# A change to a kernel

A Trainium2 kernel in raw Bass. Each change is traced through the code before it is run; then its result is given, and at the end why.

## The inputs

The reference program's inputs, by name, type and shape:

~~~text
x: float32 [3125, 256]
src: int32 [53125]
dst: int32 [53125]
edge_weight: float32 [53125]
L1_gnn_W_heads: float32 [8, 64, 256]
L1_gnn_b_heads: float32 [8, 64]
L1_gnn_a_heads: float32 [8, 128]
L1_gnn_g_heads: float32 [8, 64]
L1_gnn_beta_heads: float32 [8, 64]
L1_gnn_W_out: float32 [256, 512]
L1_gnn_b_out: float32 [256]
L1_gnn_a_out: float32 [512]
L1_gnn_g_out: float32 [256]
L1_gnn_beta_out: float32 [256]
~~~

## The kernel

This version passes the check below. Parts that the changes do not touch are left out, as marked.

~~~python
import concourse.bass as bass
from concourse import mybir
from contextlib import ExitStack
F32 = mybir.dt.float32
I32 = mybir.dt.int32
BF16 = mybir.dt.bfloat16
FP16 = mybir.dt.float16
U16 = mybir.dt.uint16
ALU = mybir.AluOpType
ACT = mybir.ActivationFunctionType
AX = mybir.AxisListType
P = 128
N = 3125
C = 256
HALF = C // 2
E = 53125
HEADS, D = 8, 64
HD = HEADS * D
T = -(-N // P)
LAST = N - (T - 1) * P
COLS = 420
FULL = E // COLS
TAIL = E - FULL * COLS
GP = 2
GROUPS = (E + T * (GP * P - 1)) // (GP * P)
CHUNKS = GROUPS * GP
QUAD = 4
QUADS = CHUNKS // QUAD
UNROLL = 4
SLOTS = UNROLL * QUAD
TILE_AT = 4
ROUNDS = CHUNKS // SLOTS
W1 = HD + HEADS
# ... lines 34 to 39 stand in the diff
RING = 2
FIELDS = 6 * P
# ... lines 42 to 44 left out
ALPHA = 0.2
GROUP = GP * P
def tiles_done(groups):
# ... lines 48 to 54 stand in the diff
def build(nc, x, src, dst, edge_weight, W_heads, b_heads, a_heads, g_heads, beta_heads,
          W_out, b_out, a_out, g_out, beta_out, out):
    ctx = ExitStack()
    with ctx:
        def sb(name, shape, dt=F32):
            return ctx.enter_context(nc.sbuf_tensor(name, shape, dt))
        def sem(name):
            return ctx.enter_context(nc.semaphore(name))
# ... lines 63 to 68 stand in the diff
        table_2 = nc.dram_tensor("table_2", (T * P, W2), F32, kind="Internal").ap()
        iota_f = sb("iota_f", [P, 512])
# ... lines 71 to 74 left out
        ident = sb("ident", [P, P])
        ident_bf = sb("ident_bf", [P, P], BF16)
        before = sb("before", [P, P])
        ones = sb("ones", [P, COLS])
        eps = sb("eps", [P, 1])
        scratch = sb("scratch", [P, 12 * HD])
# ... lines 81 to 92 stand in the diff
        def row_of(n, width=COLS):
            return scratch2[:, n * COLS:n * COLS + width]
# ... lines 95 to 101 stand in the diff
        head_mean = scratch2[:, at:at + T * HEADS].rearrange("p (t h) -> p t h", h=HEADS)
        head_var = scratch2[:, at + T * HEADS:at + 2 * T * HEADS].rearrange("p (t h) -> p t h", h=HEADS)
# ... lines 104 to 109 left out
        norm = work[:, :, 0:C]
# ... lines 111 to 120 stand in the diff
        w_part = [pairs(3 + f, BF16) for f in range(3)]
        lane = {"S": pairs(6, BF16), "D": pairs(10, BF16)}
        chunk = {"S": pairs(7, FP16), "D": pairs(11, FP16)}
        half_index = {"S": pairs(8, FP16), "D": pairs(12, FP16)}
# ... lines 125 to 134 left out
        sort_ring = sb("sort_ring", [P, BATCH * FIELDS // 2])
        def ring_field(slot, f, dt=BF16):
            a = (scratch if slot == 0 else sort_ring)[:, f * BATCH * P // 2:(f + 1) * BATCH * P // 2]
            return a.bitcast(dt).rearrange("p (j c) -> p j c", c=P)
        oh_lane = [ring_field(r, 0) for r in range(RING)]
        oh_w = [[ring_field(r, 1 + f) for f in range(3)] for r in range(RING)]
        oh_i2 = [ring_field(r, 4) for r in range(RING)]
        oh_i1 = [ring_field(r, 5, FP16) for r in range(RING)]
        s_lo = {o: sb(f"s_lo_{o}", [P, CHUNKS]) for o in "SD"}
# ... lines 144 to 146 left out
        rows_near = sb("rows_near", [P, SLOTS // 2, W1])
        rows_far = given[:, :, :].rearrange("p a c -> p (a c)")[:, 0:SLOTS // 2 * W1].rearrange("p (a c) -> p a c", c=W1)
        rows0 = rows_near[:, :, :].rearrange("p a c -> p (a c)")[:, 0:SLOTS * (HALF + 1)].rearrange("p (a c) -> p a c", c=HALF + 1)
# ... lines 150 to 169 stand in the diff
        whT = sb("whT", [P, 2, HD])
        ah = sb("ah", [P, 4 * 2 * HEADS])
# ... lines 172 to 203 left out
        col_ready = sem("col_ready")
# ... lines 205 to 210 left out
        normed = sem("normed")
# ... lines 212 to 223 stand in the diff
        z_ready = {o: sem(f"z_ready_{o}") for o in "12"}
        lrelu_ready = {o: sem(f"lrelu_ready_{o}") for o in "12"}
# ... lines 226 to 228 left out
        featT_ready = {o: sem(f"featT_ready_{o}") for o in "12"}
        dense_psum = {o: sem(f"dense_psum_{o}") for o in "12"}
        dense_dve = {o: sem(f"dense_dve_{o}") for o in "12"}
# ... lines 232 to 250 left out
        def tile_numbers(engine, o, at, n):
            return nc.values_load_multi_w_load_instructions(
                group_tile[o][0:1, bass.ds(at, n)], engines=[engine], min_val=0, max_val=T - 1,
                skip_runtime_bounds_check_because="clamped to T - 1 when made")[1]
        block = ctx.enter_context(nc.Block())
        @block.sync
        def _(sp):
# ... lines 258 to 278 left out
            sp.wait_ge(edges_sorted, 4)
            sp.dma_start(bias["1"], b_heads.rearrange("h d -> (h d)").partition_broadcast(P)).then_inc(q_gains, 16)
            sp.dma_start(bias["2"], b_out.partition_broadcast(P)).then_inc(q_gains, 16)
            sp.dma_start(gh[:, :], g_heads.rearrange("h d -> (h d)").partition_broadcast(P)).then_inc(q_gains, 16)
            sp.dma_start(betah[:, :], beta_heads.rearrange("h d -> (h d)").partition_broadcast(P)).then_inc(q_gains, 16)
            sp.dma_start(go[:, :], g_out.partition_broadcast(P)).then_inc(q_gains, 16)
            sp.dma_start(betao[:, :], beta_out.partition_broadcast(P)).then_inc(q_gains, 16)
# ... lines 286 to 292 stand in the diff
                sp.dma_start(out[t * P:t * P + n, :], final[0:n, t % 4, :]).then_inc(q_out[t % 4], 16)
            for k in range(4):
                sp.wait_ge(q_out[k], 16 * ((T + 3 - k) // 4))
        @block.gpsimd
        def _(pool):
            nc.gpsimd.iota(iota_i[:, :], pattern=[[1, 512]], base=0, channel_multiplier=0).then_inc(iota_made, 1)
# ... lines 299 to 322 stand in the diff
                ins.then_inc(pool_chain, 1)
# ... lines 324 to 335 left out
                link(g.tensor_copy(w_part[2], both(b)))
# ... lines 337 to 342 stand in the diff
            weight_parts()
            index_fields("S", 1)
            index_fields("D", 2)
            pool.wait_ge(tab_ab, 32)
            nc.gpsimd.memset(acc["D"], 0.0).then_inc(acc_zeroed, 1)
# ... lines 348 to 372 left out
            for t in range(T):
                pool.wait_ge(scaled, T + t + 1)
                nc.gpsimd.tensor_tensor(work[:, t, 0:C], work[:, t, 0:C], betao[:, :], ALU.add).then_inc(offset_added, 1)
        @block.scalar
        def _(act):
            def place_fields(part, o, b):
                n = part * BATCHES + b
                act.wait_ge(lane_ready, n + 1)
                for j in range(BATCH):
# ... lines 382 to 393 stand in the diff
                                     ACT.Relu, bias=nbias[:, bass.ds(t, 1)], scale=rstd[:, bass.ds(t, 1)]).then_inc(normed, 1)
# ... lines 395 to 411 left out
            def evacuate_features(o, t, nk):
                act.wait_ge(featT_psum[o], t + 1)
                if t >= 2:
                    act.wait_ge(dense_psum[o], t - 1)
                nc.scalar.copy(featT[:, t % 2, 0:nk], bank[t % 2][:, 0:nk]).then_inc(featT_ready[o], 1)
            def block_features(n):
                act.wait_ge(featT_psum["1"], n + 1)
# ... lines 419 to 425 stand in the diff
                    block_features(n - 2)
                if 0 <= n - 1 < len(BLOCKS):
# ... lines 428 to 435 left out
            for o, phase in (("S", 0), ("D", 1)):
                for q in range(QUADS):
                    scale_rows(o, phase, q)
                    part, po, h, b = part_beside(phase, q)
# ... lines 440 to 443 left out
            for q in range(QUADS, QUADS + 5):
# ... lines 445 to 489 stand in the diff
                if n >= 2:
                    act.wait_ge(z_done, n - 1)
                nc.scalar.activation(e, y, ACT.Relu, scale=-1.0).then_inc(act_chain, 1)
                act.wait_ge(act_chain, n + 1)
                nc.scalar.activation(e, e, ACT.Exp, scale=-1.0).then_inc(exp_ready, 1)
# ... lines 495 to 518 left out
        def _(pe):
# ... lines 520 to 553 left out
            def place(part, h, b):
# ... lines 555 to 559 left out
                for j in range(BATCH):
# ... lines 561 to 565 left out
                    last = nc.tensor.matmul(bank[2][:, at:to], oh_i2[n % RING][:, j, :], chunks, start=start, stop=stop)
                last.then_inc(col_free, 1)
            def sum_rows(o, phase, q):
                pe.wait_ge(oh_ready[o], q + 1)
                for k in range(QUAD):
                    c = q * QUAD + k
                    g, slot = c // GP, c % SLOTS
# ... lines 573 to 579 stand in the diff
                place(0, 0, b)
                if b == 14:
                    prefix(1)
            def block_dense(n):
                pe.wait_ge(featT_ready["1"], n + 1)
                for t in BLOCKS[n]:
                    at = (t - BLOCKS[n].start) * C
# ... lines 587 to 591 left out
                    for k in range(2):
                        last = nc.tensor.matmul(scores1(t), featT[:, n % 2, at + k * P:at + (k + 1) * P], ahT[:, k, :],
                                                start=(k == 0), stop=(k == 1))
# ... lines 595 to 606 stand in the diff
                if 0 <= n - 1 < len(BLOCKS):
# ... lines 608 to 610 left out
            for o, phase in (("S", 0), ("D", 1)):
                for q in range(QUADS):
                    sum_rows(o, phase, q)
                    part, po, h, b = part_beside(phase, q)
# ... lines 615 to 620 left out
            def dense_2():
                for t in range(T + 1):
# ... lines 623 to 629 left out
                    if t >= 1:
                        u = t - 1
                        pe.wait_ge(featT_ready["2"], u + 1)
                        if u >= 2:
                            pe.wait_ge(dense_dve["2"], u - 1)
                        for k in range(4):
                            last = nc.tensor.matmul(bank[2 + u % 2][:, 0:C + 2], featT[:, u % 2, k * P:(k + 1) * P], woT[:, k, :],
                                                    start=(k == 0), stop=(k == 3))
# ... lines 638 to 690 stand in the diff
            pe.wait_ge(dense_dve["2"], T)
            attend("2")
        @block.vector
        def _(dve):
# ... lines 695 to 717 left out
            v.tensor_copy(iota_chunk[:, :], iota_i[:, 0:CHUNKS])
            v.tensor_scalar(ident[:, :], iota_f[:, 0:P], row_f[:, :], None, ALU.is_equal)
# ... lines 720 to 726 stand in the diff
            def tile_statistics(t):
                v.bn_stats(stats[:, bass.ds(t, 1), :].rearrange("p t c -> p (t c)"),
                           xs[:, bass.ds(t, 1), :].rearrange("p t c -> p (t c)")).then_inc(stats_ready, 1)
# ... lines 730 to 777 left out
            def chunks_and_lanes(o, n, last):
# ... lines 779 to 786 left out
                dve.wait_ge(tiles_in_row, n + 1)
# ... lines 788 to 798 stand in the diff
                v.tensor_tensor(two(oh_lane[slot]), across(iota_lane[:, :], P), along(lane[o], P), ALU.is_equal).then_inc(lane_ready, 1)
                v.tensor_tensor(two(oh_chunk[slot][:, :, 0:width]), across(iota_chunk[:, CUT[h]:CUT[h + 1]], width),
                                along(chunk[o], width), ALU.is_equal)
# ... lines 802 to 808 stand in the diff
                dve.wait_ge(col_free, RING + (part + 1) * BATCHES)
# ... lines 810 to 812 left out
                v.tensor_copy(s_w[o][:, at:to], bank[0][:, at:to])
# ... lines 814 to 820 stand in the diff
                                ALU.is_equal).then_inc(oh_ready[o], 1)
            def add_group(o, acc, tile, g, psum, banks):
                dve.wait_ge(sum_free[o], g + banks)
# ... lines 824 to 842 stand in the diff
                        if b == BATCHES - 1:
# ... lines 844 to 865 left out
            for b in range(BATCHES):
# ... lines 867 to 878 left out
                if 17 <= b < 17 + T:
                    last = rank_tile_again(b - 17, T)
                if b == 16 + T:
                    link(last)
# ... lines 883 to 888 stand in the diff
            layer0("S", 0, lambda q: None)
            dve.wait_ge(acc_zeroed, 2)
            def dense(o, width, ns, s_src, landed, t):
# ... lines 892 to 902 stand in the diff
                degrees("D", a, b)
# ... lines 904 to 908 left out
            def beside_rows(q):
                if q == 56:
                    dve.wait_ge(sum_free["S"], GROUPS + SUMS0)
# ... lines 912 to 915 left out
                n = q - FIRST - 2
                if n == 0:
                    dve.wait_ge(q_gains, 16 * 6)
                if 0 <= n - 4 < len(BLOCKS):
                    for t in BLOCKS[n - 4]:
                        dense("1", HD, HEADS, s_src1, tab_1, t)
                if 0 <= n - 1 < len(BLOCKS):
                    scales(n, BLOCKS[n - 1].start, BLOCKS[n - 1].stop)
# ... lines 924 to 926 left out
            for n in range(4):
                beside_rows(QUADS + 2 + n)
# ... lines 929 to 935 stand in the diff
                link(v.tensor_tensor(rest[0], s_src[:, :, :], part[0], ALU.subtract))
# ... lines 937 to 989 stand in the diff
            for t in range(T + LAG):
                if t < T:
                    link(v.tensor_reduce(head_mean[:, t, :], per_head(work[:, t, :]), AX.X, ALU.add))
                    v.tensor_scalar(head_mean[:, t, :], head_mean[:, t, :], 1.0 / D, None, ALU.mult).then_inc(head_sum, 1)
# ... lines 994 to 1002 left out
            for t in range(T + 8):
# ... lines 1004 to 1006 left out
                if 2 <= t < T + 2:
                    dve.wait_ge(gained, t - 1)
                    v.tensor_tensor(work[:, t - 2, :], work[:, t - 2, :], betah[:, :], ALU.add).then_inc(offset_added, 1)
                if 5 <= t < T + 5:
                    elu(t - 5, (t - 5) % 2, work[:, t - 5, :]).then_inc(z_done, 1)
                if t >= 8:
                    dense("2", C, 1, s_src2, tab_2, t - 8)
# ... lines 1014 to 1020 stand in the diff
                dve.wait_ge(z_done, T + t + 1)
                if t >= 4:
                    dve.wait_ge(q_out[t % 4], 16 * (t // 4))
                v.tensor_tensor(final[:, t % 4, :], y, xs[:, t, :], ALU.add).then_inc(final_ready, 1)
            for t in range(T):
                v.bn_stats(stats[:, t, :], work[:, t, 0:C]).then_inc(stats_ready, 1)
# ... lines 1027 to 1055 left out
~~~

## The check

Each version is built for the chip and then run in the instruction-level simulator with its race detector on. The run must end, and the outputs must be finite and agree with the reference within bounds. A version can fail by a data race, a semaphore race, a deadlock, NaN or inf, wrong values, a read of memory that it has not written, or a refusal by the build. The simulator fills memory that was never written with NaN and refuses most reads of bytes that still belong to an earlier tile.

## Change 1, to the kernel above

~~~diff
--- before.py
+++ after.py
@@ -34,6 +34,7 @@
 W2 = C + 1
 BATCH = 10
 BATCHES = COLS // BATCH
+ACT_COLS = 4
 CUT = (0, 14 * SLOTS, CHUNKS)
 WIDEST = max(CUT[1], CHUNKS - CUT[1])
 SPREAD = 52
@@ -48,7 +49,13 @@
     return sum(1 for t in range(T) if (E + (t + 1) * (GROUP - 1)) // GROUP <= groups)
 FIRST = next(q for q in range(QUADS) if tiles_done(2 * q + 2))
 BLOCKS = [range(tiles_done(2 * q), tiles_done(2 * q + 2)) for q in range(FIRST, QUADS)]
-SUMS0 = 6
+SUMS0 = 8
+ROWS0 = 2 * SLOTS
+ROWS2 = 2 * SLOTS
+OH_QUADS = 8
+OHT_QUADS = 4
+SUMS = 6
+AHEAD = {"oh": 6, "turn": 5, "evict": 4, "score": 3}
 assert tiles_done(GROUPS) == T and all(1 <= len(b) <= 2 for b in BLOCKS) and len(BLOCKS) < 16
 assert CHUNKS % SLOTS == 0 and CHUNKS <= 512 and P * COLS >= E and FULL < P and COLS % BATCH == 0
 assert SLOT_W <= 12 * HD and T % BLOCK == 0 and all(c % 2 == 0 for c in CUT)
@@ -63,6 +70,7 @@
         ctx.enter_context(nc.allow_non_contiguous_dma(reason="small weight vectors"))
         bank = [ctx.enter_context(nc.psum_tensor(f"bank{i}", [P, 512], F32)) for i in range(8)]
         turned = [bank[i][:, 0:QUAD * P // 2].bitcast(BF16) for i in range(2)]
+        selected = [bank[i][:, QUAD * P // 2:QUAD * P // 2 + QUAD * HEADS] for i in range(2)]
         table_a = nc.dram_tensor("table_a", (T * P, HALF), F32, kind="Internal").ap()
         table_b = nc.dram_tensor("table_b", (T * P, HALF), F32, kind="Internal").ap()
         table_1 = nc.dram_tensor("table_1", (T * P, W1), F32, kind="Internal").ap()
@@ -81,12 +89,13 @@
         def carve(at, a, b):
             return scratch[:, at:at + a * b].rearrange("p (a b) -> p a b", a=a)
         in_tile = scratch[:, 0:T * COLS // 2].bitcast(BF16).rearrange("p (t c) -> p t c", t=T)
-        msg = carve(0, 2 * QUAD, HD)
+        msg_near = carve(0, 2 * QUAD, HD)
         square = carve(0, 4, HD)
         neg_exp = carve(4 * HD, 2, HD)
         final = carve(6 * HD, 4, C)
         prep = scratch[:, T * COLS // 2:T * COLS // 2 + 2 * COLS].bitcast(I32)
-        ohT = scratch[:, 8 * HD:9 * HD].bitcast(BF16).rearrange("p (a b) -> p a b", a=2)
+        ohT = scratch[:, 8 * HD:10 * HD].bitcast(BF16).rearrange("p (a b) -> p a b", a=OHT_QUADS)
+        stage_1 = carve(0, 2, W1)
         featT = carve(10 * HD, 2, HD)
         off_by = carve(10 * HD, 2 * QUAD, P)
         scratch2 = sb("scratch2", [P, 7 * COLS])
@@ -95,7 +104,9 @@
         lo_i, tile_f, pos, pos_i = row_of(0).bitcast(I32), row_of(1), row_of(2), row_of(3).bitcast(I32)
         rank = row_of(4, 2 * COLS).rearrange("p (a c) -> p a c", a=2)
         mask_now = row_of(6).bitcast(BF16).rearrange("p (a c) -> p a c", a=2)
-        s_odd, s_node = row_of(4, WIDEST), row_of(5, WIDEST)
+        s_odd, s_node = row_of(5, WIDEST), row_of(6, WIDEST)
+        more_rows0 = scratch2[:, 0:SLOTS * (HALF + 1)].rearrange("p (a c) -> p a c", c=HALF + 1)
+        msg_far = scratch2[:, 0:QUAD * HD].rearrange("p (a c) -> p a c", c=HD)
         iota_i = row_of(2, 512).bitcast(I32)
         stage = row_of(0, 2 * W1).rearrange("p (a c) -> p a c", a=2)
         at = 2 * W1
@@ -111,10 +122,10 @@
         acc = {"S": work[:, :, C:C + HALF + 1], "D": work[:, :, 0:HALF + 1]}
         s_src1 = sb("s_src1", [P, T, HEADS])
         s_src2 = sb("s_src2", [P, T, 1])
-        s_rest = [scratch[:, 9 * HD + i * T * HEADS:9 * HD + (i + 1) * T * HEADS].rearrange("p (t h) -> p t h", h=HEADS) for i in range(2)]
         given = sb("given", [P, 15, COLS])
         nat = {"src": given[:, 0, :].bitcast(I32), "dst": given[:, 1, :].bitcast(I32)}
         nat_w = given[:, 2, :]
+        half_f = given[:, 2, :]
         def pairs(row, dt):
             return given[:, row, :].bitcast(dt).rearrange("p (c two) -> p c two", two=2)
         bits = [prep[:, 0:COLS], prep[:, COLS:2 * COLS], given[:, 14, :].bitcast(I32)]
@@ -150,20 +161,47 @@
         chunk_rows = rows_near[:, :, :].rearrange("p a c -> p (a c)")[:, SLOTS * (HALF + 1):SLOTS * (HALF + 1) + BATCH * WIDEST // 2]
         oh_chunk = [a.bitcast(BF16).rearrange("p (j c) -> p j c", c=WIDEST) for a in (scratch[:, BATCH * FIELDS // 2:SLOT_W], chunk_rows)]
         def sum0(g):
-            return bank[4 + g // 2 % 3][:, g % 2 * (HALF + 1):(g % 2 + 1) * (HALF + 1)]
+            return bank[4 + g // 2 % 4][:, g % 2 * (HALF + 1):(g % 2 + 1) * (HALF + 1)]
         def scores1(t):
-            return bank[7 if t % 2 else 1][:, 0:2 * HEADS]
-        def row_slots(a, n):
-            return (rows_near if a < SLOTS // 2 else rows_far)[:, a % (SLOTS // 2):a % (SLOTS // 2) + n, :]
+            n = next(n for n, b in enumerate(BLOCKS) if t in b)
+            return bank[n % 2][:, (t - BLOCKS[n].start) * 2 * HEADS:(t - BLOCKS[n].start + 1) * 2 * HEADS]
+        def row0(n):
+            return (rows0 if n % ROWS0 < SLOTS else more_rows0)[:, n % SLOTS, :]
+        def row_slots(o, c, n):
+            if o == "1":
+                a = c % SLOTS
+                return (rows_near if a < SLOTS // 2 else rows_far)[:, a % (SLOTS // 2):a % (SLOTS // 2) + n, :]
+            a = c % ROWS2
+            half = (rows_near[:, :, :].rearrange("p a c -> p (a c)") if a < SLOTS else
+                    given[:, :, :].rearrange("p a c -> p (a c)"))[:, 0:SLOTS * W2]
+            return half.rearrange("p (a c) -> p a c", c=W2)[:, a % SLOTS:a % SLOTS + n, :]
+        def landing(o, c):
+            if o == "1":
+                return gathered[c % SLOTS], 16 * (2 * CHUNKS // ROWS0 + c // SLOTS + 1)
+            n = c % ROWS2
+            return gathered[n], 16 * (2 * CHUNKS // ROWS0 + (ROUNDS if n < SLOTS else 0) + c // ROWS2 + 1)
         oh = sb("oh", [P, SLOTS, P])
         oh_flat = oh[:, :, :].rearrange("p a c -> p (a c)")
+        given_flat = given[:, :, :].rearrange("p a c -> p (a c)")
+        oh_more = given_flat[:, SLOTS // 2 * W1:SLOTS // 2 * W1 + SLOTS * P].rearrange("p (a c) -> p a c", c=P)
+        def oh_quad(q):
+            return (oh if q % OH_QUADS < UNROLL else oh_more)[:, q % UNROLL * QUAD:(q % UNROLL + 1) * QUAD, :]
+        def msg_quad(q):
+            return msg_far if q % 3 == 2 else msg_near[:, q % 3 * QUAD:(q % 3 + 1) * QUAD, :]
         wh = oh_flat[:, 0:4 * C].rearrange("p (k c) -> p k c", c=C)
         wo = oh_flat[:, 4 * C:4 * C + 2 * HD].rearrange("p (k c) -> p k c", c=HD)
         score = sb("score", [P, 2, QUAD * HEADS])
         lrelu = sb("lrelu", [P, 2, QUAD * HEADS])
         e_att = sb("e_att", [P, 2, QUAD * HEADS])
         gains = sort_ring[:, 0:3 * (HD + C)]
-        s_parts = sort_ring[:, 3 * (HD + C):3 * (HD + C) + 3 * T * HEADS // 2].bitcast(BF16).rearrange("p (f t h) -> p f t h", f=3, h=HEADS)
+        behind = 3 * (HD + C)
+        def after_gains(n):
+            nonlocal behind
+            behind += n
+            return sort_ring[:, behind - n:behind]
+        s_parts = after_gains(3 * T * HEADS // 2).bitcast(BF16).rearrange("p (f t h) -> p f t h", f=3, h=HEADS)
+        s_rest = [after_gains(T * HEADS).rearrange("p (t h) -> p t h", h=HEADS) for i in range(2)]
+        s_edge = after_gains(4 * QUAD * HEADS).rearrange("p (a c) -> p a c", a=4)
         gh, betah = gains[:, 0:HD], gains[:, HD:2 * HD]
         go, betao = gains[:, 2 * HD:2 * HD + C], gains[:, 2 * HD + C:2 * (HD + C)]
         bias = {"1": gains[:, 2 * (HD + C):2 * (HD + C) + HD], "2": gains[:, 2 * (HD + C) + HD:3 * (HD + C)]}
@@ -212,12 +250,13 @@
         tab_ab = sem("tab_ab")
         tab_1 = [sem(f"tab_1{i}") for i in range(2)]
         tab_2 = [sem(f"tab_2{i}") for i in range(2)]
-        gathered = [sem(f"gathered{i}") for i in range(SLOTS)]
+        gathered = [sem(f"gathered{i}") for i in range(ROWS0)]
+        rows_made = sem("rows_made")
         chunks_summed = sem("chunks_summed")
         oh_ready = {o: sem(f"oh_ready_{o}") for o in "SD12"}
         sum_ready = {o: sem(f"sum_ready_{o}") for o in "12"}
         sum_free = {o: sem(f"sum_free_{o}") for o in "SD12"}
-        ohT_psum = {o: sem(f"ohT_psum_{o}") for o in "12"}
+        turn_psum = {o: sem(f"turn_psum_{o}") for o in "12"}
         ohT_ready = {o: sem(f"ohT_ready_{o}") for o in "12"}
         ssrc_ready = {o: sem(f"ssrc_ready_{o}") for o in "12"}
         off_made = {o: sem(f"off_made_{o}") for o in "12"}
@@ -286,7 +325,7 @@
             for o, table, width, landed in (("1", table_1, W1, tab_1), ("2", table_2, W2, tab_2)):
                 for t in range(T):
                     sp.wait_ge(dense_dve[o], t + 1)
-                    sp.dma_start(table[t * P:(t + 1) * P, :], stage[:, t % 2, 0:width]).then_inc(landed[t % 2], 16)
+                    sp.dma_start(table[t * P:(t + 1) * P, :], (stage_1 if o == "1" else stage)[:, t % 2, 0:width]).then_inc(landed[t % 2], 16)
             for t in range(T):
                 n = P if t < T - 1 else LAST
                 sp.wait_ge(final_ready, t + 1)
@@ -299,24 +338,28 @@
             nc.gpsimd.iota(row_i[:, :], pattern=[[0, 1]], base=0, channel_multiplier=1).then_inc(iota_made, 1)
             nc.gpsimd.memset(xs[:, T - 1, :], 0.0).then_inc(pad_row, 1)
             nc.gpsimd.memset(work[:, :, C:HD], 0.0).then_inc(acc_zeroed, 1)
-            def gather(table, to, order, c):
+            def gather(table, to, order, c, landed):
                 nc.gpsimd.indirect_dma_start(
                     out=to, out_offset=None, in_=table[:, :],
                     in_offset=bass.IndirectOffsetOnAxis(ap=s_idx[order][:, c:c + 1], axis=0),
-                ).then_inc(gathered[c % SLOTS], 16)
+                ).then_inc(landed, 16)
             def gather_layer0(phase, order, table):
                 for c in range(CHUNKS):
                     if c in CUT:
                         pool.wait_ge(edges_sorted, phase * 2 + CUT.index(c) + 1)
-                    pool.wait_ge(chunks_summed, phase * CHUNKS + c + 1)
-                    gather(table, rows0[:, c % SLOTS, 0:HALF], order, c)
+                    n = phase * CHUNKS + c
+                    if n == SLOTS:
+                        pool.wait_ge(rows_made, 1)
+                    if n >= ROWS0:
+                        pool.wait_ge(chunks_summed, n + 1 - ROWS0)
+                    gather(table, row0(n)[:, 0:HALF], order, c, gathered[n % ROWS0])
             def gather_layer1(o, table, width):
                 for c in range(CHUNKS):
                     if c >= SLOTS and o == "1":
                         pool.wait_ge(msg_ready[o], c + 1 - SLOTS)
-                    elif c >= SLOTS:
-                        pool.wait_ge(sum_ready[o], (c - SLOTS) // GP + 1)
-                    gather(table, row_slots(c % SLOTS, 1)[:, 0, 0:width], "S", c)
+                    elif c >= ROWS2 and o == "2":
+                        pool.wait_ge(sum_ready[o], (c - ROWS2) // GP + 1)
+                    gather(table, row_slots(o, c, 1)[:, 0, 0:width], "S", c, landing(o, c)[0])
             linked = [0]
             def link(ins):
                 linked[0] += 1
@@ -337,6 +380,8 @@
             def index_fields(o, n):
                 pool.wait_ge(bits_made, n)
                 g.tensor_copy(half_index[o], both(bits[0]))
+                if o == "S":
+                    g.tensor_copy(half_f, bits[0])
                 link(g.tensor_tensor(bits[1], bits[1], bits[2], ALU.add))
                 g.tensor_scalar(odd_and_lo[o], bits[1], 1.0, None, ALU.add).then_inc(fields_made, 1)
             pool.wait_ge(q_edges["w"], 32)
@@ -382,12 +427,16 @@
                     c = b * BATCH + j
                     last = nc.scalar.activation(oh_i2[n % RING][:, j, :], oh_lane[n % RING][:, j, :], ACT.Copy,
                                                 scale=odd_and_lo[o][:, c:c + 1])
+                    if part == 0 and j < ACT_COLS:
+                        last = nc.scalar.activation(oh_i1[n % RING][:, j, :], oh_lane[n % RING][:, j, :], ACT.Copy,
+                                                    scale=half_f[:, c:c + 1])
                 last.then_inc(fields_ready, 1)
             def scale_rows(o, phase, q):
                 for k in range(QUAD):
-                    c, slot = q * QUAD + k, (q * QUAD + k) % SLOTS
-                    act.wait_ge(gathered[slot], 16 * (phase * ROUNDS + c // SLOTS + 1))
-                    nc.scalar.activation(rows0[:, slot, 0:HALF], rows0[:, slot, 0:HALF], ACT.Copy,
+                    c = q * QUAD + k
+                    n = phase * CHUNKS + c
+                    act.wait_ge(gathered[n % ROWS0], 16 * (n // ROWS0 + 1))
+                    nc.scalar.activation(row0(n)[:, 0:HALF], row0(n)[:, 0:HALF], ACT.Copy,
                                          scale=s_w[o][:, c:c + 1]).then_inc(rows_scaled, 1)
             def normalise(t):
                 nc.scalar.activation(norm[:, bass.ds(t, 1), :].rearrange("p t c -> p (t c)"), xs[:, bass.ds(t, 1), :].rearrange("p t c -> p (t c)"),
@@ -419,7 +468,7 @@
                 if n >= 2:
                     act.wait_ge(dense_psum["1"], BLOCKS[n - 2].stop)
                 w = C * len(BLOCKS[n])
-                nc.scalar.copy(featT[:, n % 2, 0:w], bank[0][:, 0:w]).then_inc(featT_ready["1"], 1)
+                nc.scalar.copy(featT[:, n % 2, 0:w], bank[n % 2][:, 0:w]).then_inc(featT_ready["1"], 1)
             def beside_rows(q):
                 n = q - FIRST - 3
                 if 0 <= n - 2 < len(BLOCKS):
@@ -445,45 +494,41 @@
                 beside_rows(q)
             def attend(o):
                 heads = HEADS if o == "1" else 1
-                def one_hots(q, u):
-                    side = u % 2 * QUAD
-                    if not isinstance(q, int) or q >= 2:
+                def one_hots(q):
+                    side = q % 2 * QUAD
+                    if q >= 2:
                         act.wait_ge(oh_ready[o], q - 1)
+                    if q >= OH_QUADS:
+                        act.wait_ge(sum_ready[o], 2 * (q - OH_QUADS) + 2)
                     for k in range(QUAD):
                         last = nc.scalar.activation(off_by[:, side + k, :], iota_f[:, 0:P], ACT.Abs, scale=-1.0,
-                                                    bias=s_lo["S"][:, bass.ds(q * QUAD + k, 1)])
+                                                    bias=s_lo["S"][:, q * QUAD + k:q * QUAD + k + 1])
                     last.then_inc(off_made[o], 1)
                     act.wait_ge(off_made[o], q + 1)
-                    nc.scalar.activation(oh[:, u % UNROLL * QUAD:(u % UNROLL + 1) * QUAD, :], off_by[:, side:side + QUAD, :], ACT.Relu,
+                    nc.scalar.activation(oh_quad(q), off_by[:, side:side + QUAD, :], ACT.Relu,
                                          scale=-1.0, bias=ones[:, 0:1]).then_inc(oh_ready[o], 1)
-                def transposed(q, u):
-                    act.wait_ge(ohT_psum[o], q + 1)
-                    nc.scalar.activation(ohT[:, u % 2, :], turned[u % 2], ACT.Copy).then_inc(ohT_ready[o], 1)
-                def weights(q, u):
+                def evict(turn, score):
+                    act.wait_ge(turn_psum[o], turn + 1)
+                    if turn < QUADS:
+                        nc.scalar.activation(ohT[:, turn % OHT_QUADS, :], turned[turn % 2], ACT.Copy).then_inc(ohT_ready[o], 1)
+                    if 0 <= score < QUADS:
+                        if score >= 4:
+                            act.wait_ge(z_ready[o], score - 3)
+                        n = QUAD * heads
+                        nc.scalar.activation(s_edge[:, score % 4, 0:n], selected[score % 2][:, 0:n], ACT.Copy).then_inc(ssrc_ready[o], 1)
+                def weights(q):
                     act.wait_ge(lrelu_ready[o], q + 1)
-                    nc.scalar.activation(e_att[:, u % 2, 0:QUAD * heads], lrelu[:, u % 2, 0:QUAD * heads], ACT.Exp,
+                    nc.scalar.activation(e_att[:, q % 2, 0:QUAD * heads], lrelu[:, q % 2, 0:QUAD * heads], ACT.Exp,
                                          scale=-1.0).then_inc(e_ready[o], 1)
-                def turn(i):
-                    for u in range(UNROLL):
-                        q = i * UNROLL + u
-                        if not isinstance(i, int) or q + 1 < QUADS:
-                            weights(i * UNROLL + (u + 1), u + 1)
-                        if not isinstance(i, int) or q + 2 < QUADS:
-                            transposed(i * UNROLL + (u + 2), u)
-                        if not isinstance(i, int) or q + 3 < QUADS:
-                            if not isinstance(i, int) or q >= 1:
-                                act.wait_ge(sum_ready[o], i * (2 * UNROLL) + 2 * u)
-                            one_hots(i * UNROLL + (u + 3), u + 3)
                 act.wait_ge(dense_psum[o], T)
-                for q in range(3):
-                    one_hots(q, q)
-                transposed(0, 0)
-                transposed(1, 1)
-                weights(0, 0)
-                turn(0)
-                for i in range(1, ROUNDS - 1):
-                    turn(i)
-                turn(ROUNDS - 1)
+                for q in range(-AHEAD["oh"], QUADS):
+                    if 0 <= q + 1 < QUADS:
+                        weights(q + 1)
+                    turn = q + AHEAD["evict"]
+                    if 0 <= turn < QUADS + AHEAD["turn"] - AHEAD["score"]:
+                        evict(turn, turn + AHEAD["score"] - AHEAD["turn"])
+                    if q + AHEAD["oh"] < QUADS:
+                        one_hots(q + AHEAD["oh"])
             def elu_exponential(n, slot, y):
                 e = neg_exp[:, slot, 0:y.shape[-1]]
                 act.wait_ge(offset_added, n + 1)
@@ -573,7 +618,7 @@
                     if k == 0:
                         pe.wait_ge(sum_free[o], g + QUAD // GP)
                     pe.wait_ge(rows_scaled, phase * CHUNKS + c + 1)
-                    nc.tensor.matmul(sum0(g), oh[:, slot, :], rows0[:, slot, :],
+                    nc.tensor.matmul(sum0(g), oh[:, slot, :], row0(phase * CHUNKS + c),
                                      start=(k % GP == 0), stop=(k % GP == GP - 1)).then_inc(chunks_summed, 1)
             pe.wait_ge(w_evac, 1)
             for b in range(BATCHES):
@@ -595,12 +640,12 @@
                     last.then_inc(dense_psum["1"], 1)
             def block_transposes(n):
                 pe.wait_ge(normed, T + BLOCKS[n].stop)
-                if n >= 1:
-                    pe.wait_ge(featT_ready["1"], n)
+                if n >= 2:
+                    pe.wait_ge(dense_dve["1"], BLOCKS[n - 2].stop)
                 for t in BLOCKS[n]:
                     at = (t - BLOCKS[n].start) * C
                     for k in range(2):
-                        last = nc.tensor.transpose(bank[0][:, at + k * P:at + (k + 1) * P], norm[:, t, k * P:(k + 1) * P], ident[:, :])
+                        last = nc.tensor.transpose(bank[n % 2][:, at + k * P:at + (k + 1) * P], norm[:, t, k * P:(k + 1) * P], ident[:, :])
                 last.then_inc(featT_psum["1"], 1)
             def beside_rows(q):
                 n = q - FIRST - 4
@@ -638,53 +683,53 @@
                         last.then_inc(dense_psum["2"], 1)
             def attend(o):
                 heads, width = (HEADS, HD) if o == "1" else (1, C)
-                def transposed(q, u):
+                def transposed(q):
                     pe.wait_ge(oh_ready[o], q + 1)
                     for k in range(QUAD):
-                        upper = oh[:, u % UNROLL * QUAD + k, :].bitcast(BF16)[:, 1:2 * P:2]
-                        last = nc.tensor.transpose(turned[u % 2][:, k * P:(k + 1) * P], upper, ident_bf[:, :])
-                    last.then_inc(ohT_psum[o], 1)
-                def source_scores(q, u, tiles):
+                        upper = oh_quad(q)[:, k, :].bitcast(BF16)[:, 1:2 * P:2]
+                        last = nc.tensor.transpose(turned[q % 2][:, k * P:(k + 1) * P], upper, ident_bf[:, :])
+                    return last
+                def source_scores(q, tiles):
                     pe.wait_ge(ohT_ready[o], q + 1)
                     if q == 0:
                         pe.wait_ge(s_split, int(o))
                     for k in range(QUAD):
                         for f in range(3):
-                            last = nc.tensor.matmul(bank[2 + u % 2][:, k * heads:(k + 1) * heads], ohT[:, u % 2, k * P:(k + 1) * P],
+                            last = nc.tensor.matmul(selected[q % 2][:, k * heads:(k + 1) * heads], ohT[:, q % OHT_QUADS, k * P:(k + 1) * P],
                                                     s_parts[:, f, bass.ds(tiles[k // 2], 1), 0:heads].rearrange("p t h -> p (t h)"),
                                                     start=(f == 0), stop=(f == 2))
-                    last.then_inc(ssrc_ready[o], 1)
-                def sums(q, u):
+                    return last
+                def sums(q):
                     for k in range(QUAD):
+                        g = q * 2 + k // GP
                         if k % GP == 0:
-                            pe.wait_ge(sum_free[o], q * 2 + (k // GP + 1))
+                            pe.wait_ge(sum_free[o], g + 1)
                         pe.wait_ge(msg_ready[o], q * QUAD + (k + 1))
-                        m = msg[:, u % 2 * QUAD + k, 0:width]
+                        m = msg_quad(q)[:, k, 0:width]
                         if o == "1":
-                            lanes, rows = oh[:, u * QUAD + k, :], m
+                            lanes, rows = oh_quad(q)[:, k, :], m
                         else:
-                            lanes, rows = m[:, 0:P], row_slots(u * QUAD + k, 1)[:, 0, 0:width]
-                        mm = nc.tensor.matmul(bank[4 + u % 2 * 2 + k // GP][:, 0:width], lanes, rows,
+                            lanes, rows = m[:, 0:P], row_slots(o, q * QUAD + k, 1)[:, 0, 0:width]
+                        mm = nc.tensor.matmul(bank[2 + g % SUMS][:, 0:width], lanes, rows,
                                               start=(k % GP == 0), stop=(k % GP == GP - 1))
                         if k % GP == GP - 1:
                             mm.then_inc(sum_ready[o], 1)
-                def turn(i):
-                    n = 2 * UNROLL if not isinstance(i, int) or i < ROUNDS - 1 else 2 * UNROLL - 2
-                    tiles = tile_numbers(mybir.EngineType.PE, "S", i * (2 * UNROLL) + (TILE_AT + 2), n)
-                    for u in range(UNROLL):
-                        q = i * UNROLL + u
-                        if not isinstance(i, int) or q + 1 < QUADS:
-                            source_scores(i * UNROLL + (u + 1), u + 1, tiles[2 * u:2 * u + 2])
-                        if not isinstance(i, int) or q + 2 < QUADS:
-                            transposed(i * UNROLL + (u + 2), u + 2)
-                        sums(q, u)
-                transposed(0, 0)
-                transposed(1, 1)
-                source_scores(0, 0, tile_numbers(mybir.EngineType.PE, "S", TILE_AT, 2))
-                turn(0)
-                for i in range(1, ROUNDS - 1):
-                    turn(i)
-                turn(ROUNDS - 1)
+                for q in range(-AHEAD["turn"], QUADS):
+                    turn, score = q + AHEAD["turn"], q + AHEAD["score"]
+                    if score >= 0 and score % 4 == 0 and score < QUADS:
+                        tiles = tile_numbers(mybir.EngineType.PE, "S", TILE_AT + 2 * score, min(8, GROUPS - 2 * score))
+                    if score < QUADS:
+                        if turn >= 2 and turn < QUADS + 2:
+                            pe.wait_ge(ohT_ready[o], turn - 1)
+                        if score >= 2:
+                            pe.wait_ge(ssrc_ready[o], score - 1)
+                        if turn < QUADS:
+                            last = transposed(turn)
+                        if score >= 0:
+                            last = source_scores(score, tiles[score % 4 * 2:score % 4 * 2 + 2])
+                        last.then_inc(turn_psum[o], 1)
+                    if q >= 0:
+                        sums(q)
             pe.wait_ge(dense_dve["1"], T)
             attend("1")
             dense_2()
@@ -720,7 +765,6 @@
             v.tensor_scalar(ident_bf[:, :], iota_f[:, 0:P], row_f[:, :], None, ALU.is_equal)
             link(v.tensor_scalar(before[:, :], iota_f[:, 0:P], row_f[:, :], None, ALU.is_gt))
             dve.sem_inc(consts_made, 1)
-            dve.sem_inc(chunks_summed, SLOTS)
             dve.sem_inc(col_free, RING)
             for o in "SD":
                 dve.sem_inc(sum_free[o], SUMS0)
@@ -788,11 +832,11 @@
                 v.tensor_copy(group_tile[o][0:1, TILE_AT:], bank[7][0:1, 2 * P:2 * P + GROUPS])
             def place_batch(part, o, h, b):
                 n, width = part * BATCHES + b, CUT[h + 1] - CUT[h]
-                slot, cols = n % RING, slice(b * BATCH, (b + 1) * BATCH)
+                slot = n % RING
                 def two(a):
                     return a.rearrange("p j (c two) -> p j c two", two=2)
-                def along(a, w):
-                    return a[:, cols, :].unsqueeze(2).to_broadcast([P, BATCH, w // 2, 2])
+                def along(a, w, skip=0):
+                    return a[:, b * BATCH + skip:(b + 1) * BATCH, :].unsqueeze(2).to_broadcast([P, BATCH - skip, w // 2, 2])
                 def across(a, w):
                     return a.rearrange("p (c two) -> p c two", two=2).unsqueeze(1).to_broadcast([P, BATCH, w // 2, 2])
                 dve.wait_ge(col_free, n + 1)
@@ -802,7 +846,9 @@
                 dve.wait_ge(lane_ready, n + 1)
                 for f in range(3):
                     v.tensor_tensor(two(oh_w[slot][f]), two(oh_lane[slot]), along(w_part[f], P), ALU.mult)
-                v.tensor_tensor(two(oh_i1[slot]), two(oh_lane[slot]), along(half_index[o], P), ALU.mult).then_inc(col_ready, 1)
+                skip = ACT_COLS if part == 0 else 0
+                v.tensor_tensor(two(oh_i1[slot][:, skip:, :]), two(oh_lane[slot][:, skip:, :]), along(half_index[o], P, skip),
+                                ALU.mult).then_inc(col_ready, 1)
             def merge(part, o, h):
                 at, to = CUT[h], CUT[h + 1]
                 odd, node = s_odd[:, 0:to - at], s_node[:, 0:to - at]
@@ -814,7 +860,9 @@
                 link(v.scalar_tensor_tensor(out=s_lo[o][:, at:to], in0=odd, scalar=-float(P), in1=node, op0=ALU.mult, op1=ALU.add))
                 dve.sem_inc(edges_sorted, 1)
             def one_hots(o, phase, q):
-                dve.wait_ge(chunks_summed, phase * CHUNKS + q * QUAD + QUAD)
+                n = phase * CHUNKS + (q + 1) * QUAD
+                if n > SLOTS:
+                    dve.wait_ge(chunks_summed, n - SLOTS)
                 v.tensor_tensor(oh[:, q * QUAD % SLOTS:q * QUAD % SLOTS + QUAD, :],
                                 iota_f[:, 0:P].unsqueeze(1).to_broadcast([P, QUAD, P]),
                                 s_lo[o][:, q * QUAD:(q + 1) * QUAD].unsqueeze(2).to_broadcast([P, QUAD, P]),
@@ -824,19 +872,22 @@
                 a = acc[:, bass.ds(tile, 1), :].rearrange("p t c -> p (t c)")
                 v.tensor_add(a, a, psum).then_inc(sum_free[o], 1)
             def add_sums(o, phase, q, tiles):
-                dve.wait_ge(chunks_summed, SLOTS + phase * CHUNKS + QUAD * (q + 1))
+                dve.wait_ge(chunks_summed, phase * CHUNKS + QUAD * (q + 1))
                 for j in range(2):
                     g = q * 2 + j
                     add_group(o, acc[o], tiles[j], g, sum0(g), SUMS0)
             def layer0(o, phase, between):
                 one_hots(o, phase, 0)
+                added = 0
                 for q in range(QUADS + 2):
-                    if q % 4 == 0:
-                        tiles = tile_numbers(mybir.EngineType.DVE, o, TILE_AT + 2 * q - 4, min(8, GROUPS + 4 - 2 * q))
                     if q + 1 < QUADS:
                         one_hots(o, phase, q + 1)
-                    if q >= 2:
-                        add_sums(o, phase, q - 2, tiles[q % 4 * 2:q % 4 * 2 + 2])
+                    lag = 3 if q < FIRST + 2 else 2
+                    while added <= q - lag:
+                        if added % 4 == 0:
+                            tiles = tile_numbers(mybir.EngineType.DVE, o, TILE_AT + 2 * added, min(8, GROUPS - 2 * added))
+                        add_sums(o, phase, added, tiles[added % 4 * 2:added % 4 * 2 + 2])
+                        added += 1
                     part, po, h, b = part_beside(phase, q)
                     if b is not None:
                         place_batch(part, po, h, b)
@@ -883,6 +934,7 @@
                 place_batch(0, "S", 0, b)
             merge(0, "S", 0)
             chunks_and_lanes("D", 1, None)
+            v.memset(more_rows0[:, :, HALF:HALF + 1], 1.0).then_inc(rows_made, 1)
             dve.wait_ge(acc_zeroed, 1)
             dve.wait_ge(pe_chain, 1)
             dve.wait_ge(fields_made, 2)
@@ -892,11 +944,12 @@
                 dve.wait_ge(dense_psum[o], t + 1)
                 if t >= 2:
                     dve.wait_ge(landed[t % 2], 16 * (t // 2))
-                v.tensor_tensor(stage[:, t % 2, 0:width], bank[2 + t % 2][:, 0:width], bias[o], ALU.add)
+                to = (stage_1 if o == "1" else stage)[:, t % 2, :]
+                v.tensor_tensor(to[:, 0:width], bank[2 + t % 2][:, 0:width], bias[o], ALU.add)
                 s = scores1(t) if o == "1" else bank[2 + t % 2][:, width:width + 2]
                 b_s = bah if o == "1" else bao
                 v.tensor_tensor(s_src[:, t, :], s[:, 0:ns], b_s[:, 0:ns], ALU.add)
-                v.tensor_tensor(stage[:, t % 2, width:width + ns], s[:, ns:2 * ns], b_s[:, ns:2 * ns], ALU.add).then_inc(dense_dve[o], 1)
+                v.tensor_tensor(to[:, width:width + ns], s[:, ns:2 * ns], b_s[:, ns:2 * ns], ALU.add).then_inc(dense_dve[o], 1)
             def block_rows(n):
                 a, b = BLOCKS[n].start, BLOCKS[n].stop
                 dve.wait_ge(sum_free["D"], SUMS0 + 2 * (FIRST + n + 1))
@@ -929,7 +982,7 @@
             def attend(o):
                 heads, width = (HEADS, HD) if o == "1" else (1, C)
                 acc = work[:, :, 0:width]
-                dve.sem_inc(sum_free[o], 4)
+                dve.sem_inc(sum_free[o], SUMS)
                 part, rest = [s_parts[:, f, :, 0:heads] for f in range(3)], [r[:, :, 0:heads] for r in s_rest]
                 s_src = s_src1 if o == "1" else s_src2
                 link(v.tensor_copy(part[0], s_src[:, :, :]))
@@ -937,53 +990,47 @@
                 link(v.tensor_copy(part[1], rest[0]))
                 link(v.tensor_tensor(rest[1], rest[0], part[1], ALU.subtract))
                 v.tensor_copy(part[2], rest[1]).then_inc(s_split, 1)
-                def scores(i, q, u):
+                def scores(q):
                     n = QUAD * heads
                     dve.wait_ge(ssrc_ready[o], q + 1)
                     for k in range(QUAD):
-                        b = u % UNROLL * QUAD + k
-                        dve.wait_ge(gathered[b], i * 16 + 16 * ((1 + int(o)) * ROUNDS + 1 + u // UNROLL))
-                    v.tensor_tensor(score[:, u % 2, 0:n].rearrange("p (k h) -> p k h", h=heads),
-                                    bank[2 + u % 2][:, 0:n].rearrange("p (k h) -> p k h", h=heads),
-                                    row_slots(u % UNROLL * QUAD, QUAD)[:, :, width:width + heads], ALU.add).then_inc(z_ready[o], 1)
+                        dve.wait_ge(*landing(o, q * QUAD + k))
+                    v.tensor_tensor(score[:, q % 2, 0:n].rearrange("p (k h) -> p k h", h=heads),
+                                    s_edge[:, q % 4, 0:n].rearrange("p (k h) -> p k h", h=heads),
+                                    row_slots(o, q * QUAD, QUAD)[:, :, width:width + heads], ALU.add).then_inc(z_ready[o], 1)
                     dve.wait_ge(z_ready[o], q + 1)
-                    v.scalar_tensor_tensor(out=lrelu[:, u % 2, 0:n], in0=score[:, u % 2, 0:n], scalar=ALPHA,
-                                           in1=score[:, u % 2, 0:n], op0=ALU.mult, op1=ALU.max).then_inc(lrelu_ready[o], 1)
-                def messages(q, u):
+                    v.scalar_tensor_tensor(out=lrelu[:, q % 2, 0:n], in0=score[:, q % 2, 0:n], scalar=ALPHA,
+                                           in1=score[:, q % 2, 0:n], op0=ALU.mult, op1=ALU.max).then_inc(lrelu_ready[o], 1)
+                def messages(q):
                     dve.wait_ge(e_ready[o], q + 1)
                     for k in range(QUAD):
-                        row = row_slots(u * QUAD + k, 1)[:, 0, 0:width]
-                        e, m = e_att[:, u % 2, k * heads:(k + 1) * heads], msg[:, u % 2 * QUAD + k, 0:width]
+                        row = row_slots(o, q * QUAD + k, 1)[:, 0, 0:width]
+                        e, m = e_att[:, q % 2, k * heads:(k + 1) * heads], msg_quad(q)[:, k, 0:width]
                         if heads == 1:
-                            ins = v.tensor_scalar(m[:, 0:P], oh[:, u * QUAD + k, :], e, None, ALU.mult)
+                            ins = v.tensor_scalar(m[:, 0:P], oh_quad(q)[:, k, :], e, None, ALU.mult)
                         else:
                             ins = v.tensor_tensor(m.rearrange("p (h d) -> p h d", h=heads),
                                                   row.rearrange("p (h d) -> p h d", h=heads),
                                                   e.unsqueeze(2).to_broadcast([P, heads, D]), ALU.mult)
                         ins.then_inc(msg_ready[o], 1)
-                def add_groups(q, u, tiles):
+                def add_groups(q, tiles):
                     for j in range(2):
                         dve.wait_ge(sum_ready[o], q * 2 + (j + 1))
-                        add_group(o, acc, tiles[j], q * 2 + j, bank[4 + u % 2 * 2 + j][:, 0:width], 4)
-                def turn(i):
-                    tiles = tile_numbers(mybir.EngineType.DVE, "S", i * (2 * UNROLL) + (TILE_AT - 2), 2 * UNROLL)
-                    for u in range(UNROLL):
-                        q, static = i * UNROLL + u, isinstance(i, int)
-                        messages(q, u)
-                        if not static or q + 1 < QUADS:
-                            scores(i, i * UNROLL + (u + 1), u + 1)
-                        if not static or q >= 1:
-                            add_groups(i * UNROLL + (u - 1), u - 1, tiles[2 * u:2 * u + 2])
-                scores(0, 0, 0)
-                turn(0)
-                for i in range(1, ROUNDS - 1):
-                    turn(i)
-                turn(ROUNDS - 1)
-                add_groups(QUADS - 1, UNROLL - 1, tile_numbers(mybir.EngineType.DVE, "S", TILE_AT + GROUPS - 2, 2))
+                        add_group(o, acc, tiles[j], q * 2 + j, bank[2 + (q * 2 + j) % SUMS][:, 0:width], SUMS)
+                scores(0)
+                for q in range(QUADS + 2):
+                    if q % 4 == 0:
+                        tiles = tile_numbers(mybir.EngineType.DVE, "S", TILE_AT + 2 * q - 4, min(8, GROUPS + 4 - 2 * q))
+                    if q < QUADS:
+                        messages(q)
+                    if q + 1 < QUADS:
+                        scores(q + 1)
+                    if q >= 2:
+                        add_groups(q - 2, tiles[q % 4 * 2:q % 4 * 2 + 2])
             dve.wait_ge(acc_cleared, T)
             dve.wait_ge(dense_dve["1"], T)
             attend("1")
-            dve.wait_ge(sum_free["1"], GROUPS + 4)
+            dve.wait_ge(sum_free["1"], GROUPS + SUMS)
             def per_head(a):
                 return a.rearrange("p (h d) -> p h d", h=HEADS)
             LAG = 3
@@ -1014,7 +1061,7 @@
             dve.wait_ge(acc_cleared, 2 * T)
             dve.wait_ge(dense_dve["2"], T)
             attend("2")
-            dve.wait_ge(sum_free["2"], GROUPS + 4)
+            dve.wait_ge(sum_free["2"], GROUPS + SUMS)
             def finish(t):
                 y = work[:, t, 0:C]
                 elu(T + t, (T + t) % 2, y).then_inc(z_done, 1)
~~~

### Trace

1. Hunks in order.
- Constants: `ACT_COLS` 4, `SUMS0` 6→8, `ROWS0`=`ROWS2`=32, `OH_QUADS` 8, `OHT_QUADS` 4, `SUMS` 6, `AHEAD`.
- `selected`: banks 0/1, fp32 columns 256:288, beside `turned` (0:256).
- `scratch`: `ohT` grows to 8·HD:10·HD; `stage_1` at 0:1040; `s_rest` moves to `sort_ring`.
- `scratch2`: `s_odd`/`s_node` to rows 5/6; `more_rows0` at 0:2064, `msg_far` at 0:2048; `half_f` aliases `nat_w`.
- `sum0` on banks 4-7; `scores1` on `bank[n % 2]`; `row0`, `row_slots`, `landing`, `oh_more`, `oh_quad`, `msg_quad`, `s_edge`.
- Semaphores: 32 `gathered`, `rows_made`, `turn_psum`.
- SP reads `stage_1`. Pool: new gather waits, `half_f` copy.
- ACT: part of `oh_i1`, `row0`, `block_features` on `bank[n % 2]`, new `attend`.
- PE: `row0`, `block_transposes` bank and wait, new `attend`, sums on banks 2-7.
- DVE: seed of `chunks_summed` removed, `skip`, new waits, lag 3/2, memset, new `attend`.

2. Constants. T=25, GROUPS=(53125+25·255)//256=232, CHUNKS=464, QUADS=116, SLOTS=16, ROUNDS=29, WIDEST=max(224,240)=240. `tiles_done`: tile t ends at group (53125+(t+1)·255)//256: 208 for t=0, 209, 210, up to 232. FIRST: 2q+2≥208 gives 103. BLOCKS has 13 entries: {0}, {1,2}, …, {23,24}.

3. Space of views. `more_rows0` 16·129=2064 ≤ 2100, where `s_odd` starts; row 6 ends at 2760 ≤ 2940. `oh_more`: 8·520=4160 to 6208 ≤ 15·420=6300. Layer 2 rows: 16·257=4112, below both 4160 limits. `sort_ring` holds 3840; `behind` = 2304+300+400+128 = 3132. All fit, and no new SBUF tensor is added.

4. `gathered` counts. Layer 0 makes 928 gathers over 32 semaphores, 29 each. `scale_rows` waits `16 * (n // ROWS0 + 1)`: n=0→16, n=32→32, n=927→464. `landing("1", 0)` = 16·30; layer 1 adds 29 to slots 0-15. `landing("2", 0)` = 16·(29+29+1), `landing("2", 16)` = 16·30. Slot reuse: gather n waits `chunks_summed ≥ n+1-32`, the matmul of chunk n-32. The counts agree.

5. `chunks_summed` without its seed. `one_hots` for q writes slots last read by chunks up to (q+1)·4-17; the wait `n - SLOTS` covers them (q=4: 4). `add_sums` waits 4(q+1), the stop matmul of quad q. PE waits `sum_free ≥ g+2` with seed 8: quad q needs 2q-6 adds, that is quad q-4, the previous user of bank 4+q%4. At DVE trip q the wait in `one_hots(q+1)` needs PE quad q-3, which needs adds through q-7, long issued. The last trip q=117, lag 2, adds 115. No cycle.

6. `half_f`. Pool writes `given[:, 2, :]`, previously `nat_w`, after `weight_parts()`, whose `link` chain is on Pool. `fields_made` is incremented after the copy behind a `link`. ACT reads it after `lane_ready`. Whether DVE waits `fields_made` before the first `place_batch` lies in left-out lines. ACT writes `oh_i1[:, 0:4]`, DVE `[:, 4:]`: disjoint, and `last` carries `fields_ready`.

7. `more_rows0` ones column: written by the memset, Pool waits `rows_made` at n=16, ACT waits the gather, PE waits `rows_scaled`. It overlays `lo_i` to `rank`; their last readers are partly left out. `stage_1` replaces `stage` because `stage` lies under `more_rows0`; it overlays ring slot 0, whose last use falls in left-out lines (`part_beside`).

8. Banks 0/1 in the blocks. `block_transposes(n)` writes `bank[n % 2][:, 0:512]`. ACT copies it after `featT_psum ≥ n+1`. `block_dense(n)` waits `featT_ready ≥ n+1`, then writes `scores1` into the same bank at 0:16 or 16:32. DVE's `dense` reads `scores1(t)` after `dense_psum ≥ t+1`. Transposes of n+2 wait `dense_dve ≥ BLOCKS[n].stop`, which also implies ACT's copy. That reuse is closed.

9. Inside one block of two tiles. Does tile 2's score matmul race DVE's read for tile 1? Block 1 is {1,2}, bank 1. `last.then_inc(dense_psum["1"], 1)` is indented inside `for t in BLOCKS[n]`, once per tile, consistent with `dense_psum ≥ t+1` and the later wait for T. DVE reads `bank[1][:, 0:16]` once `dense_psum` reaches 2. PE writes `bank[1][:, 16:32]` for tile 2 after that increment. The old code put odd and even tiles in banks 7 and 1, so the two never shared a bank. Lines 587-591 are left out; a wait there on tile t-2 would suit `bank[2 + t % 2]` but does not order tile 1's read. The Trainium skill, PSUM — Partial Sum Buffer, states that two engines on one bank × quadrant collide even at disjoint columns. Could DVE already know tile 2 done? DVE trip q runs `dense` for block q-FIRST-6, block 1 at q=110. PE's `beside_rows` uses n=q-FIRST-4; `block_dense(n - 1)` stands under the printed guard, so block 1 is computed at PE q=109, after `sum_rows` of that quad or just before 110's. At DVE trip 110, `one_hots(111)` waits for quad 107 and `add_sums` with lag 2 waits for quad 108. Neither follows PE's dense of block 1. With the exact call in left-out lines the offset may shift by one, so the lack of order is likely, not proven.

10. Attend, banks 0/1. PE trip writes `turned[turn % 2]` and `selected[score % 2]`; score = turn-2, same bank, one `turn_psum` increment. ACT `evict(turn)` reads both after `turn_psum ≥ turn+1`. PE trip turn+2 waits `ohT_ready ≥ turn+1` and `ssrc_ready ≥ score+1`. For turn 116, 117 only the `ssrc_ready` wait matters; `ohT_ready ≥ 115, 116` is reachable. `turn_psum` reaches 118 as awaited. Scores use `start=(f == 0)` on consecutive matmuls, so clearing bits harms no open group.

11. `ohT` slot turn%4 was last read by `source_scores(turn-4)` in PE trip turn-2, covered by `turn_psum`. `s_edge` reuse waits `z_ready ≥ score-3`. `oh_quad` reuse waits `sum_ready` of quad q-8, which for layer 2 follows `msg_ready`.

12. `msg_quad` ring of 3: `messages(q)` overwrites quad q-3; DVE trip q-1 ran `add_groups(q-3)`, waiting `sum_ready ≥ 2(q-3)+2`. Closed. `e_att[q % 2]`: `weights(q+1)` waits `lrelu_ready ≥ q+2`, issued after `messages(q)` and behind the `z_ready` wait, as DVE is FIFO. Sum banks: g waits `sum_free ≥ g+1`, seed 6, so add g-6 done. ACT trip q `one_hots(q+6)` needs sums(q-2), PE trip q needs `oh_ready ≥ q+6` from ACT trip q-1. No cycle appears.

13. Bank 2 and 3 at the start of `attend`: PE waits `dense_dve ≥ T` first. `s_edge`, `s_parts`, `s_rest` are written before being read.

14. Weighing. Counts, space and the attend pipeline close. The open item is step 9: PE's write of the second tile's scores against DVE's read of the first tile's scores in one bank, with no printed wait between them; it is a failure if the detector treats PSUM per bank. Aliases under `stage_1`, `half_f` and `more_rows0` add further race risk resting on left-out lines. The forecast is a data race, with a pass as the next most likely result.

Verdict before the run: it fails with a data race (chance of passing: 40 in 100).

### Result

The version failed with a data race.

~~~text
PsumBankConflict: PSUM bank conflict (core 0): DVE READ(bank1) and the earlier PE WRITE(bank1) both use PSUM bank 1, partitions 0-31, and nothing orders them: the earlier instruction is PE instruction #9368 and engine DVE is only synchronized with PE instructions through #9364.
Prior Instruction I-26636 :  PE Matmult out=[dt.float32@bank1_set+16:[[512, 128], [1, 16]]] in=[dt.float32@ahT_set+16:[[32, 128], [1, 16]], dt.float32@scratch_set+6016:[[6144, 128], [1, 128]]] start_tensor_calc=False stop_tensor_calc=True tile_size=(128, 128) tile_position=(0, 0)  update:S[dense_psum_1]++1
Current Instruction I-52078 : DVE TensorTensor out=[dt.float32@s_src1_set+8:[[200, 128], [1, 8]]] in=[dt.float32@bank1_set:[[512, 128], [1, 8]], dt.float32@bah_set:[[16, 128], [1, 8]]] op=AluOpType.add 
~~~

## Trying a fix

Step 9 found this fault. PE #9368 is tile 2's score matmul, writing bank 1 from column 16; the DVE add reads tile 1's scores there, ordered only through PE #9364. DVE must wait for the block's last dense increment: `dense_psum["1"]` 3, not 2.

~~~diff
--- before.py
+++ after.py
@@ -942,5 +942,5 @@
             dve.wait_ge(acc_zeroed, 2)
             def dense(o, width, ns, s_src, landed, t):
-                dve.wait_ge(dense_psum[o], t + 1)
+                dve.wait_ge(dense_psum[o], next(b.stop for b in BLOCKS if t in b) if o == "1" else t + 1)
                 if t >= 2:
                     dve.wait_ge(landed[t % 2], 16 * (t // 2))
~~~

Every score write of a block now precedes DVE's first score read, and `block_transposes` keeps the bank until both reads finish. The risk is a deadlock: PE's second tile must not need DVE's first. Its left-out wait is likely `dense_dve` at `t - 1`, met by the previous block. Races hidden in `attend`, through the new overlays, remain possible, but steps 10 to 12 hold, so a pass is favoured. Chance of passing: 77 in 100.

The patched version passed the check.

The pass confirms that `dense` may wait for the block's last `dense_psum["1"]` increment without a deadlock; the patched version was not run on a chip. The patch cures the fault. In a two-tile block it gives up the overlap of DVE's first `dense` with PE's second tile. The first add into `stage_1` reads `bank[2 + t % 2]`, not the score bank, so it needs only the old wait for `t + 1`, and the block's wait could stand just before the `s_src` add. The forecast's `t - 1` was a guess at a left-out line.

## Why change 1 failed

The deciding rule is in the Trainium skill, PSUM — Partial Sum Buffer: two engines may not use one bank × quadrant at once, even on disjoint columns. Before the change `bank[7 if t % 2 else 1]` kept neighbouring tiles' scores in different banks, so a wait for the tile's own increment was enough.

By that page, an overlap on a chip raises `PSUM_COLLISION` and can give the reader wrong data (not run).

The trace in hindsight. Step 9 decided it: it named the bank, DVE's read and PE's write that the message reports. The result settles step 9's doubt about the left-out lines, since DVE is synchronized only through #9364, and step 14's condition, since the detector reports the bank and partitions 0-31. Steps 6 and 7 rested on left-out lines for `half_f`, `more_rows0` and `stage_1`. The patched version keeps those aliases unchanged and the simulator accepts them, which settles nothing about a chip.

To carry over. When a change packs several tiles' matmul outputs into one PSUM bank at different columns, check that every PE write into that bank, in the quadrants that the reader uses, is ordered against the read: either the reader's wait covers the write, or the write waits for the read. A wait for the tile being read orders only that tile's write and the PE writes before it.
